# A change to a kernel

A Trainium2 kernel in raw Bass for eight cores. Each change is traced through the code before it is run; then its result is given, and at the end why.

## The inputs

From the reference program:

~~~python
kernel_name = 'mk_sandwich_d1_jaxref_1024_737a38'
~~~

The reference program's inputs, by name, type and shape, before any split over the cores:

~~~text
L0_attn_x: float32 [8, 4096, 1024]
L0_attn_ln1_g: float32 [1024]
L0_attn_ln1_b: float32 [1024]
L0_attn_ln2_g: float32 [1024]
L0_attn_ln2_b: float32 [1024]
L0_attn_Wq: float32 [1024, 1024]
L0_attn_bq: float32 [1024]
L0_attn_Wk: float32 [1024, 1024]
L0_attn_bk: float32 [1024]
L0_attn_Wv: float32 [1024, 1024]
L0_attn_bv: float32 [1024]
L0_attn_Wi: float32 [1024, 1]
L0_attn_bi: float32 [1]
L0_attn_Wf: float32 [1024, 1]
L0_attn_bf: float32 [1]
L0_attn_Wo: float32 [1024, 1024]
L0_attn_bo: float32 [1024]
L0_attn_W1: float32 [1024, 3072]
L0_attn_b1: float32 [3072]
L0_attn_W2: float32 [3072, 1024]
L0_attn_b2: float32 [1024]
L0_ffn_fc1_A: float32 [256, 1024, 64]
L0_ffn_fc1_B: float32 [256, 64, 4096]
L0_ffn_fc2_A: float32 [256, 4096, 64]
L0_ffn_fc2_B: float32 [256, 64, 1024]
L0_ffn_fc1_logits: float32 [256]
L0_ffn_fc2_logits: float32 [256]
~~~

## The kernel

This version passes the check below. Parts that the changes do not touch are left out, as marked.

~~~python
import numpy as np
import ml_dtypes
from contextlib import ExitStack
import concourse.bass as bass
import concourse.mybir as mybir
from concourse.bass_utils import run_bass_kernel_spmd
F32 = mybir.dt.float32
BF16 = mybir.dt.bfloat16
U32 = mybir.dt.uint32
AF = mybir.ActivationFunctionType
ALU = mybir.AluOpType
AX = mybir.AxisListType
f32 = np.float32
S, D, NT = 4096, 1024, 32
HA = 3072
FF = 4096
NEXP, RK, TOPK = 256, 64, 32
EPS = 1e-5
NG = 8
FILL0, PER = 3, 5
SET_LOG, SET_EXP, SET_GELU = "natural_log_exp_and_others", "exp_and_others", "gelu_apprx_tanh_and_others"
class Count:
    def __init__(self, sem):
        self.sem = sem
        self.n = 0
    def up(self):
        self.n += 1
        return self.sem, 1
    def now(self):
        return self.sem, self.n
def build_program():
    nc = bass.Bass("TRN2", target_bir_lowering=False)
    st = ExitStack()
    def din(name, shape, dt=F32):
        return nc.dram_tensor(name, shape, dt, kind="ExternalInput").ap()
    def dint(name, shape, dt=F32):
        return nc.dram_tensor(name, shape, dt).ap()
    def sb(name, shape, dt=F32):
        return st.enter_context(nc.sbuf_tensor(name, shape, dt))[:, :]
    def ps(name, cols, dt=F32):
        return st.enter_context(nc.psum_tensor(name, [128, cols], dt))[:, :]
    def sem(name):
        return st.enter_context(nc.semaphore(name))
    def sems(name, n):
        return [sem(f"{name}_{p}") for p in range(n)]
    x_d = din("x", [S, D])
    wv_d = din("wv", [D, D])
    wo_d = din("wo", [D, D])
    wfi_d = din("wfi", [128, 16])
    w1a_d = din("w1a", [D, HA])
    w2a_d = din("w2a", [HA, D])
    bv_d = din("bv", [1, D])
    bo_d = din("bo", [1, D])
# ... lines 54 to 69 left out
    out_d = nc.dram_tensor("out", [S, D], F32, kind="ExternalOutput").ap()
# ... lines 71 to 78 left out
    H = sb("H", [128, 16384], BF16)
    HT = sb("HT", [128, 4096], BF16)
    HH = sb("HH", [128, 4096], BF16)
    X = sb("X", [128, 8192], BF16)
    Y = sb("Y", [128, 4096], BF16)
# ... lines 84 to 111 left out
    ylt = sb("ylt", [128, 1])
    powc = sb("powc", [128, 1])
    C = ps("C", 1024)
    VO = ps("VO", 1024)
    N = ps("N", 1024)
    M = ps("M", 512)
    T = ps("T", 1024, BF16)
    def fv(region, o, cols):
        return region[:, o:o + 2 * cols].bitcast(F32)
    blk = [W1[:, b * 8192:(b + 1) * 8192] for b in range(3)]
    resw = [W2[:, h * 8192:(h + 1) * 8192] for h in range(2)]
    stg = [fv(W2, 16384 + s * 1024, 512) for s in range(8)] + [fv(W1, 16384 + s * 1024, 512) for s in range(8)]
    tk = fv(H, 0, 2048)
    z = [fv(H, p * 2048, 1024) for p in range(2)]
    bvb, bob = fv(H, 4096, 1024), fv(H, 6144, 1024)
    rst = fv(H, 8192, 1024)
    wst = [H[:, 10240 + s * 512:10752 + s * 512] for s in range(4)]
    xr = [fv(H, 12288 + p * 2048, 1024) for p in range(2)]
    vt = [Y[:, p * 1024:(p + 1) * 1024] for p in range(2)]
    rbf = Y[0:1, 2048:3072]
    Lm = [fv(Y, 3072 + p * 256, 128) for p in range(2)]
    Eb = Y[:, 3584:3712]
    sc = [Y[:, 3712 + p * 128:3840 + p * 128] for p in range(2)]
    brow = Y[0:1, 3968:4096]
    xs = [fv(X, s * 2048, 1024) for s in range(4)]
    hh = [HH[:, i * 1024:(i + 1) * 1024] for i in range(4)]
    hT = [HT[:, c * 512:(c + 1) * 512] for c in range(8)]
    mh = [H[:, j * 512:(j + 1) * 512] for j in range(24)]
    pr = [fv(H, 12288 + s * 1024, 512) for s in range(2)]
    b2b = fv(H, 14336, 1024)
    xbr = [fv(E2, p * 2048, 1024) for p in range(2)]
    xrr = [fv(E2, 4096 + p * 2048, 1024) for p in range(2)]
    y = [fv(Y, p * 2048, 1024) for p in range(2)]
    gh = [H[:, j * 512:(j + 1) * 512] for j in range(32)]
    xn3 = xs[0:2]
    x1r = xs[2:4]
    BK = [C[:, 0:512], C[:, 512:1024], M[:, :]]
    YP = [VO, N]
    def wv_b(c):
        return E1[:, c * 1024:(c + 1) * 1024]
    def wo_b(c):
        return E2[:, c * 1024:(c + 1) * 1024]
    def w1a_piece(n):
        o = (8192, 12288, 16384, 20480, 0, 4096)[n]
        return W1[:, o:o + 4096]
    def w1a(j, c):
        return w1a_piece(j // 4)[:, c * 512 + (j % 4) * 128:c * 512 + (j % 4 + 1) * 128]
    def w2a_piece(q):
        o = (16384, 0, 8192)[q]
        return W2[:, o:o + 8192]
    def w2a(fb, n):
        return w2a_piece(fb // 8)[:, (fb % 8) * 1024 + n * 512:(fb % 8) * 1024 + (n + 1) * 512]
    def w1c_piece(n):
        return W1[:, n * 4096:(n + 1) * 4096] if n < 6 else E1[:, (n - 6) * 4096:(n - 5) * 4096]
    def w1c(j, c):
        return w1c_piece(j // 4)[:, c * 512 + (j % 4) * 128:c * 512 + (j % 4 + 1) * 128]
    def w2c_piece(q):
        return W2[:, q * 8192:(q + 1) * 8192] if q < 3 else E2
    def w2c(fb, n):
        return w2c_piece(fb // 8)[:, (fb % 8) * 1024 + n * 512:(fb % 8) * 1024 + (n + 1) * 512]
    def composed(j):
        k, b = j // 8, j % 8
        if k < 8:
            return w1c_d[:, k * 4096 + b * 512:k * 4096 + (b + 1) * 512]
        fb, n = (k - 8) * 4 + b % 4, b // 4
        return w2c_d[:, fb * 1024 + n * 512:fb * 1024 + (n + 1) * 512]
    def fills(t):
        if t < FILL0 or t > 30:
            return [None] * 5
        if t < 19:
            return [(t - FILL0) * 5 + b for b in range(5)]
        return [80 + (t - 19) * 4 + b for b in range(4)] + [None]
    def slot(u):
        if u < 32:
            return u % 16, u // 16 + 1
        return u % 8, 2 + (u - 32) // 8 + 1
    def ln_source(v):
        if v < 32:
            return x_d[v * 128:(v + 1) * 128, :]
        if v < 64:
            return xb_d[(v - 32) * 128:(v - 31) * 128, :]
        return x1_d[(v - 64) * 128:(v - 63) * 128, :]
    def rows(t_d, u):
        return t_d[u * 128:(u + 1) * 128, :]
    s_ct = sem("s_ct")
    s_cc = sem("s_cc")
    s_bb = sem("s_bb")
    s_wv, s_wo, s_wfi = sem("s_wv"), sem("s_wo"), sem("s_wfi")
    s_dve, s_act = sem("s_dve"), sem("s_act")
    s_tkp, s_tkv, s_tka = sem("s_tkp"), sem("s_tkv"), sem("s_tka")
    s_idx = sem("s_idx")
    s_stg, s_blk, s_cst = sems("s_stg", 16), sems("s_blk", 3), sems("s_cst", 4)
    s_scl, s_cmm, s_cev = sem("s_scl"), sem("s_cmm"), sem("s_cev")
    s_x = sems("s_x", 4)
    s_var, s_rs, s_hh = sem("s_var"), sem("s_rs"), sem("s_hh")
    s_tr, s_te = sem("s_tr"), sem("s_te")
    s_fi, s_zg, s_ln, s_lg = sem("s_fi"), sem("s_zg"), sem("s_ln"), sem("s_lg")
    s_L, s_d, s_E, s_dec, s_sc = sem("s_L"), sem("s_d"), sem("s_E"), sem("s_dec"), sem("s_sc")
    s_m, s_den, s_n = sem("s_m"), sem("s_den"), sem("s_n")
    s_xr, s_xs = sems("s_xr", 2), sems("s_xs", 2)
    s_xin, s_xb = sem("s_xin"), sem("s_xb")
    s_v, s_vt, s_o, s_z, s_th = sem("s_v"), sem("s_vt"), sem("s_o"), sem("s_z"), sem("s_th")
    s_st, s_rst, s_rbf = sem("s_st"), sem("s_rst"), sem("s_rbf")
    s_w1a, s_w2a = sems("s_w1a", 6), sems("s_w2a", 3)
    s_b2b = sem("s_b2b")
    s_mm1, s_p, s_lr, s_mh, s_mm2 = sem("s_mm1"), sem("s_p"), sem("s_lr"), sem("s_mh"), sem("s_mm2")
    s_xbr, s_xrr, s_xb2 = sems("s_xbr", 2), sems("s_xrr", 2), sem("s_xb2")
    s_y, s_yv, s_yr, s_x1 = sem("s_y"), sem("s_yv"), sem("s_yr"), sem("s_x1")
    s_x1s = sems("s_x1s", 2)
    s_w1c, s_w2c = sems("s_w1c", 8), sems("s_w2c", 4)
    s_x3, s_v3, s_r3, s_h3 = sems("s_x3", 2), sem("s_v3"), sem("s_r3"), sem("s_h3")
    s_t3, s_e3 = sem("s_t3"), sem("s_e3")
    s_mm3, s_ge, s_mm4 = sem("s_mm3"), sem("s_ge"), sem("s_mm4")
    s_ov, s_or, s_oy, s_out = sem("s_ov"), sem("s_or"), sem("s_oy"), sem("s_out")
    s_x1r, s_os = sems("s_x1r", 2), sems("s_os", 2)
    dv, ac = Count(s_dve), Count(s_act)
    lrb, gt, osc = tk[:, 0:512], tk[:, 512:1536], tk[:, 1536:1664]
    pair, rk, gm, nm = tk[:, 1664:1672], tk[:, 1680:1684], tk[:, 1684:1686], tk[:, 1686:1688]
    em, mk, emm, tot = tk[:, 1688:1692], tk[:, 1692:1696], tk[:, 1696:1700], tk[:, 1700:1704]
    ssum, sinv = tk[:, 1704:1706], tk[:, 1706:1708]
    slots, rsel, idf = tk[0:32, 1712:1716], tk[0:32, 1728:1792], tk[:, 1792:1824]
    lrow, ctk, sel = rst[0:1, 0:512], tk[:, 1828:1867], tk[0:32, 1872:2016]
    lcol, iota32, kvals, r64 = ctk[:, 0:4], ctk[:, 4:36], ctk[:, 36:38], ctk[:, 38:39]
    hsel, qsel = sel[:, 0:128], sel[:, 128:144]
    with nc.Block() as block:
        @block.sync
        def _(e):
            def load_x(v):
                if v >= 4:
                    e.wait_ge(s_hh, v - 3)
                if 32 <= v < 64:
                    u = v - 32
                    e.wait_ge(s_xs[u % 2], 16 * (u // 2 + 1))
                if v >= 64:
                    u = v - 64
                    e.wait_ge(s_x1s[u % 2], 16 * (u // 2 + 1))
                e.dma_start(xs[v % 4], ln_source(v)).then_inc(s_x[v % 4], 16)
            def load_xr(t):
                if t >= 2:
                    e.wait_ge(s_xs[t % 2], 16 * (t // 2))
                e.dma_start(xr[t % 2], rows(x_d, t)).then_inc(s_xr[t % 2], 16)
            def store_composed(j):
                if j is not None:
                    e.wait_ge(s_cev, j + 1)
                    e.dma_start(composed(j), wst[j % 4]).then_inc(s_cst[j % 4], 16)
            def load_res(u):
                p = u % 2
                if u >= 2:
                    e.wait_ge(s_x1, u - 1)
                e.dma_start(xbr[p], rows(xb_d, u)).then_inc(s_xbr[p], 16)
                e.dma_start(xrr[p], rows(x_d, u)).then_inc(s_xrr[p], 16)
            for out, in_ in ((lrow, lrow_d), (c_ones, onesq_d), (ctk, ctk_d), (sel, sel_d)):
                e.dma_start(out, in_).then_inc(s_ct, 16)
            for v in range(4):
                load_x(v)
            e.dma_start(bfi, bfi_d.partition_broadcast(128)).then_inc(s_cc, 16)
            for out, in_ in ((c_idb, idb_d), (gb, gb_d), (c_tri, tri_d), (c_mstr, mstr_d),
                             (c_onesb, onesb_d), (b1c, b1c_d)):
                e.dma_start(out, in_).then_inc(s_cc, 16)
            e.dma_start(bvb, bv_d.partition_broadcast(128)).then_inc(s_bb, 16)
            e.dma_start(bob, bo_d.partition_broadcast(128)).then_inc(s_bb, 16)
            load_xr(0)
            load_xr(1)
            for v in range(4, 8):
                load_x(v)
            for t in range(NT):
                fl = fills(t)
                q, G = t % 4, t // 4
                store_composed(fl[0])
                e.wait_ge(s_xb, t + 1)
                e.dma_start(rows(xb_d, t), xr[t % 2]).then_inc(s_xs[t % 2], 16)
                for f in fl[1:5]:
                    store_composed(f)
                if t == 1:
                    for i in range(4):
                        load_x(8 + i)
                elif t > 1 and q < 2 and G + 2 <= 9:
                    for i in range(2):
                        load_x(4 * (G + 2) + 2 * q + i)
                if t + 2 < NT:
                    load_xr(t + 2)
            for p in range(2):
                e.wait_ge(s_xs[p], 16 * (NT // 2))
            e.dma_start(b2b, b2a_d.partition_broadcast(128)).then_inc(s_b2b, 16)
            e.wait_ge(s_z, 2 * NT)
            load_res(0)
            load_res(1)
            for p in range(4):
                e.wait_ge(s_cst[p], 16 * 32)
            for n in (6, 7):
                e.dma_start(w1c_piece(n), w1c_d[:, n * 4096:(n + 1) * 4096]).then_inc(s_w1c[n], 16)
            for g in range(NG):
                if g + 2 <= 8:
                    for i in range(4):
                        load_x(32 + 4 * (g + 2) + i)
                if g == 7:
                    e.wait_ge(s_mm1, 24 * NG)
                    for n in range(6):
                        e.dma_start(w1c_piece(n), w1c_d[:, n * 4096:(n + 1) * 4096]).then_inc(s_w1c[n], 16)
                for i in range(4):
                    u = 4 * g + i
                    e.wait_ge(s_x1, u + 1)
                    e.dma_start(rows(x1_d, u), y[u % 2]).then_inc(s_x1s[u % 2], 16)
                    if u + 2 < NT:
                        load_res(u + 2)
            e.wait_ge(s_mm2, NT)
            for q in range(4):
                e.dma_start(w2c_piece(q), w2c_d[:, q * 8192:(q + 1) * 8192]).then_inc(s_w2c[q], 16)
            def load_x3(v):
                if v < 6:
                    e.wait_ge(s_hh, 68)
                else:
                    e.wait_ge(s_h3, v - 5)
                e.dma_start(xn3[v % 2], rows(x1_d, v)).then_inc(s_x3[v % 2], 16)
            def load_x1r(u):
                if u < 2:
                    e.wait_ge(s_hh, 68)
                else:
                    e.wait_ge(s_out, u - 1)
                e.dma_start(x1r[u % 2], rows(x1_d, u)).then_inc(s_x1r[u % 2], 16)
            for p in range(2):
                e.wait_ge(s_x1s[p], 16 * (NT // 2))
            load_x3(4)
            load_x3(5)
            load_x1r(0)
            load_x1r(1)
            for g in range(NG):
                for i in range(4):
                    if 4 * g + 6 + i < NT:
                        load_x3(4 * g + 6 + i)
                for i in range(4):
                    u = 4 * g + i
                    e.wait_ge(s_out, u + 1)
                    e.dma_start(rows(out_d, u), y[u % 2]).then_inc(s_os[u % 2], 16)
                    if u + 2 < NT:
                        load_x1r(u + 2)
            for p in range(2):
                e.wait_ge(s_os[p], 16 * (NT // 2))
        @block.gpsimd
        def _(e):
            def gather_res(w, half, q0=0, q1=16):
                for q in range(q0, q1):
                    u = w * 32 + half * 16 + q
                    p, uses = slot(u)
                    if u >= 32:
                        e.wait_ge(s_scl, max(u - 7, 32))
                    elif u >= 16:
                        e.wait_ge(s_scl, u - 15)
                    e.indirect_dma_start(stg[p], None, a1t_d if w == 0 else b2t_d,
                                         bass.IndirectOffsetOnAxis(idx[:, w * 16 + q:w * 16 + q + 1], 0),
                                         element_offset=half * 512).then_inc(s_stg[p], 16)
            def gather_blk(k):
                w = k // 8
                if k == 2:
                    e.wait_ge(s_scl, 32)
                for q in range(16):
                    if k == 9:
                        if q % 4 == 0:
                            e.wait_ge(s_cmm, 56 + q // 4)
                    elif k >= 2 and q % 2 == 0 and k + q > 2:
                        e.wait_ge(s_cmm, 8 * (k - 2) + q // 2)
                    e.indirect_dma_start(blk[k % 3][:, q * 512:(q + 1) * 512], None, b1t_d if w == 0 else a2t_d,
                                         bass.IndirectOffsetOnAxis(idx[:, w * 16 + q:w * 16 + q + 1], 0),
                                         element_offset=(k % 8) * 512).then_inc(s_blk[k % 3], 16)
            e.memset(powc, -0.5)
            e.wait_ge(s_x[1], 16)
            for c in range(8):
                e.dma_start(wv_b(c), rows(wv_d, c)).then_inc(s_wv, 16)
            e.dma_start(wfi, wfi_d).then_inc(s_wfi, 16)
            for c in range(8):
                e.dma_start(wo_b(c), rows(wo_d, c)).then_inc(s_wo, 16)
            e.wait_ge(s_idx, 1)
            gather_res(0, 0)
            gather_blk(0)
            gather_res(0, 1)
            for k in range(1, 9):
                gather_blk(k)
            gather_res(1, 0, 0, 8)
            gather_blk(9)
            gather_res(1, 0, 8, 16)
            gather_res(1, 1)
            for k in range(10, 12):
                gather_blk(k)
            def load_w1a(n):
                e.dma_start(w1a_piece(n).rearrange("p (c f) -> p c f", c=8),
                            w1a_d.rearrange("(c p) f -> p c f", p=128)[:, :, n * 512:(n + 1) * 512]
                            ).then_inc(s_w1a[n], 16)
            def load_w2a(q):
                e.dma_start(w2a_piece(q).rearrange("p (c f) -> p c f", c=8),
                            w2a_d.rearrange("(c p) f -> p c f", p=128)[:, q * 8:(q + 1) * 8, :]
                            ).then_inc(s_w2a[q], 16)
            e.wait_ge(s_scl, 64)
            load_w2a(0)
            for k in range(12, 16):
                gather_blk(k)
            e.wait_ge(s_cmm, 8 * 14)
            load_w1a(0)
            load_w1a(1)
            e.wait_ge(s_cmm, 8 * 15)
            load_w1a(2)
            load_w1a(3)
            e.wait_ge(s_cmm, 8 * 16)
            load_w1a(4)
            load_w1a(5)
            load_w2a(1)
            load_w2a(2)
            e.wait_ge(s_b2b, 16)
            for u in range(NT):
                p = u % 2
                e.wait_ge(s_xbr[p], 16 * (u // 2 + 1))
                e.tensor_tensor(xbr[p], xbr[p], b2b, op=ALU.add).then_inc(s_xb2, 1)
            def norm3(v):
                e.wait_ge(s_v3, v - 3)
                e.tensor_tensor(rs1[v % 2][:, 0:1], lnt[:, v % 2:v % 2 + 1], powc, op=ALU.pow).then_inc(s_r3, 1)
            for g in range(NG):
                for i in range(4):
                    v = 4 * (g + 1) + i
                    if v < NT:
                        norm3(v)
                for i in range(4):
                    u = 4 * g + i
                    e.wait_ge(s_ov, u + 1)
                    e.tensor_tensor(yrs[u % 2], ylt if u % 2 == 0 else lnt[:, 4:5], powc, op=ALU.pow).then_inc(s_or, 1)
        @block.tensor
        def _(e):
            e.wait_ge(s_ct, 16 * 4)
            e.matmul(C[:, 0:512], c_ones[0:1, :], lrow, start=True, stop=True).then_inc(s_tkp, 1)
            e.wait_ge(s_tkv, 1)
            e.matmul(C[:, 512:516], c_ones, emm, start=True, stop=True).then_inc(s_tkp, 1)
            e.wait_ge(s_tkv, 2)
            for w in range(2):
                for c in range(2):
                    k = 2 * w + c
                    mm = e.matmul(C[0:32, 520 + 2 * w:522 + 2 * w], osc[:, k * 32:(k + 1) * 32],
                                  pair[:, 2 * k:2 * k + 2], start=(c == 0), stop=(c == 1))
            mm.then_inc(s_tkp, 1)
            e.wait_ge(s_tkv, 3)
            e.matmul(C[:, 576:640], hsel, rsel, start=True, stop=True).then_inc(s_tkp, 1)
            def transposes(L, p):
                if p == 0:
                    e.wait_ge(s_hh, 4 * L + 4)
                if L + p > 0:
                    e.wait_ge(s_te, 4 * L + p)
                for c2 in range(2):
                    for i in range(4):
                        tr = e.transpose(T[:, c2 * 512 + i * 128:c2 * 512 + (i + 1) * 128],
                                         hh[i][:, (2 * p + c2) * 128:(2 * p + c2 + 1) * 128], c_idb)
                tr.then_inc(s_tr, 1)
            def gates(G):
                e.wait_ge(s_te, 4 * G + 4)
                if G >= 1:
                    e.wait_ge(s_dec, 4 * G)
                for i in range(4):
                    for c in range(8):
                        mm = e.matmul(M[:, 2 * i:2 * i + 2], hT[c][:, i * 128:(i + 1) * 128],
                                      wfi[:, 2 * c:2 * c + 2], start=(c == 0), stop=(c == 7))
                mm.then_inc(s_fi, 1)
            def value(t):
                e.wait_ge(s_te, 4 * (t // 4) + 4)
                if t == 1:
                    e.wait_ge(s_z, 2)
                if t >= 2:
                    e.wait_ge(s_rst, t - 1)
                for n in range(2):
                    for c in range(8):
                        mm = e.matmul(VO[:, n * 512:(n + 1) * 512], hT[c][:, (t % 4) * 128:(t % 4 + 1) * 128],
                                      wv_b(c)[:, n * 512:(n + 1) * 512], start=(c == 0), stop=(c == 7))
                    mm.then_inc(s_v, 1)
            def ogate(t):
                for n in range(2):
                    e.wait_ge(s_vt, 2 * t + 1 + n)
                    for c in range(8):
                        mm = e.matmul(VO[:, n * 512:(n + 1) * 512], hT[c][:, (t % 4) * 128:(t % 4 + 1) * 128],
                                      wo_b(c)[:, n * 512:(n + 1) * 512], start=(c == 0), stop=(c == 7))
                    mm.then_inc(s_o, 1)
            def decays(t):
                e.wait_ge(s_L, t + 1)
                if t == 0:
                    e.wait_ge(s_zg, 1)
                else:
                    e.wait_ge(s_rst, t)
                e.matmul(M[:, 128:256], Lm[t % 2], c_tri, start=True, stop=True).then_inc(s_d, 1)
            def att_main(t):
                e.wait_ge(s_sc, t + 1)
                e.wait_ge(s_vt, 2 * t + 2)
                e.wait_ge(s_dec, t + 1)
                e.wait_ge(s_zg, min((t + 1) // 4 + 1, 8))
                if t >= 1:
                    e.wait_ge(s_n, t)
                last = t == 0
                e.matmul(N[:, 0:512], sc[t % 2], vt[t % 2][:, 0:512], start=True, stop=last)
                e.matmul(N[:, 512:1024], sc[t % 2], vt[t % 2][:, 512:1024], start=True, stop=last)
                mm = e.matmul(M[:, 8:9], sc[t % 2], c_onesb, start=True, stop=last)
                if t >= 1:
                    e.wait_ge(s_rbf, t)
                    e.matmul(M[:, 8:9], brow, rbd[0:1, :], start=False, stop=True)
                    e.matmul(N[:, 0:512], brow, rbf[:, 0:512], start=False, stop=True)
                    mm = e.matmul(N[:, 512:1024], brow, rbf[:, 512:1024], start=False, stop=True)
                mm.then_inc(s_m, 1)
            def att_state(t):
                e.wait_ge(s_z, 2 * (t + 2))
                e.wait_ge(s_den, t + 1)
                col = sc[t % 2][:, 127:128]
                e.matmul(VO[0:1, 0:512], col, vt[t % 2][:, 0:512], start=True, stop=True)
                e.matmul(VO[0:1, 512:1024], col, vt[t % 2][:, 512:1024], start=True, stop=True)
                e.matmul(M[0:1, 9:10], col, c_onesb, start=True, stop=True).then_inc(s_st, 1)
            def compose(j):
                if j is None:
                    return
                k, b = j // 8, j % 8
                if b == 0:
                    e.wait_ge(s_blk[k % 3], 256 * (k // 3 + 1))
                if b == 0 or b == 4:
                    e.wait_ge(s_scl, 32 * (k // 8) + 16 * (b // 4 + 1))
                if j >= 2:
                    e.wait_ge(s_cev, j - 1)
                for q in range(16):
                    if k < 8:
                        l = resw[b // 4][:, q * 512 + (b % 4) * 128:q * 512 + (b % 4 + 1) * 128]
                        r = blk[k % 3][:, q * 512:(q + 1) * 512]
                    else:
                        l = blk[k % 3][:, q * 512 + (b % 4) * 128:q * 512 + (b % 4 + 1) * 128]
                        r = resw[b // 4][:, q * 512:(q + 1) * 512]
                    mm = e.matmul(C[:, (j % 2) * 512:(j % 2 + 1) * 512], l, r, start=(q == 0), stop=(q == 15))
                mm.then_inc(s_cmm, 1)
            def hidden(g, j):
                jj = 24 * g + j
                if g == 0 and j % 4 == 0:
                    e.wait_ge(s_w1a[j // 4], 16)
                if jj >= 3:
                    e.wait_ge(s_p, jj - 2)
                elif jj == 2:
                    e.wait_ge(s_den, NT)
                else:
                    e.wait_ge(s_cev, 127 + jj)
                for c in range(8):
                    mm = e.matmul(BK[jj % 3], w1a(j, c), hT[c], start=(c == 0), stop=(c == 7))
                mm.then_inc(s_mm1, 1)
            e.wait_ge(s_cc, 16 * 7)
            for p in range(4):
                transposes(0, p)
            e.wait_ge(s_wfi, 16)
            gates(0)
            e.wait_ge(s_wv, 16 * 8)
            value(0)
            decays(0)
            e.wait_ge(s_wo, 16 * 8)
            ogate(0)
            for t in range(NT):
                fl = fills(t)
                q, G = t % 4, t // 4
                if q == 3 and G + 1 < 8:
                    gates(G + 1)
                if t + 1 < NT:
                    value(t + 1)
                compose(fl[0])
                if t == NT - 1:
                    e.wait_ge(s_te, 4 * 8 + 4)
                    hidden(0, 0)
                    hidden(0, 1)
                att_main(t)
                if t + 1 < NT:
                    ogate(t + 1)
                if q == 2:
                    transposes(G + 1, 0)
                compose(fl[1])
                if q == 2:
                    transposes(G + 1, 1)
                compose(fl[2])
                if q == 2:
                    transposes(G + 1, 2)
                if t + 1 < NT:
                    att_state(t)
                compose(fl[3])
                if q == 2:
                    transposes(G + 1, 3)
                if t + 1 < NT:
                    decays(t + 1)
                compose(fl[4])
            for g in range(NG):
                e.wait_ge(s_te, 4 * (8 + g) + 4)
                for j in range(2 if g == 0 else 0, 24):
                    hidden(g, j)
                for i in range(4):
                    u = 4 * g + i
                    if u >= 2:
                        e.wait_ge(s_y, u - 1)
                    elif u == 1:
                        e.wait_ge(s_n, NT)
                    else:
                        e.wait_ge(s_rst, NT - 1)
                    for fb in range(24):
                        if i == 0:
                            e.wait_ge(s_mh, 24 * g + fb + 1)
                        if u == 0 and fb % 8 == 0:
                            e.wait_ge(s_w2a[fb // 8], 16)
                        if fb == 8:
                            transposes(9 + g, i)
                        for n in range(2):
                            mm = e.matmul(YP[u % 2][:, n * 512:(n + 1) * 512], mh[fb][:, i * 128:(i + 1) * 128],
                                          w2a(fb, n), start=(fb == 0), stop=(fb == 23))
                    mm.then_inc(s_mm2, 1)
            def transposes3(L, p):
                if p == 0:
                    e.wait_ge(s_h3, 4 * L)
                if L > 1 or p > 0:
                    e.wait_ge(s_e3, 4 * (L - 1) + p)
                for c2 in range(2):
                    for i in range(4):
                        tr = e.transpose(T[:, c2 * 512 + i * 128:c2 * 512 + (i + 1) * 128],
                                         hh[i][:, (2 * p + c2) * 128:(2 * p + c2 + 1) * 128], c_idb)
                tr.then_inc(s_t3, 1)
            e.wait_ge(s_te, 4 * 16 + 4)
            e.wait_ge(s_p, 24 * NG)
            for g in range(NG):
                if g >= 1:
                    e.wait_ge(s_e3, 4 * g)
                for j in range(32):
                    jj = 32 * g + j
                    if g == 0 and j % 4 == 0:
                        e.wait_ge(s_w1c[j // 4], 16)
                    if jj >= 3:
                        e.wait_ge(s_ge, jj - 2)
                    for c in range(8):
                        mm = e.matmul(BK[jj % 3], w1c(j, c), hT[c], start=(c == 0), stop=(c == 7))
                    mm.then_inc(s_mm3, 1)
                for i in range(4):
                    u = 4 * g + i
                    if u >= 2:
                        e.wait_ge(s_oy, u - 1)
                    else:
                        e.wait_ge(s_y, NT - 1 + u)
                    for fb in range(32):
                        if i == 0:
                            e.wait_ge(s_ge, 32 * g + fb + 1)
                        if u == 0 and fb % 8 == 0:
                            e.wait_ge(s_w2c[fb // 8], 16)
                        if fb == 8 and g + 1 < NG:
                            transposes3(g + 1, i)
                        for n in range(2):
                            mm = e.matmul(YP[u % 2][:, n * 512:(n + 1) * 512], gh[fb][:, i * 128:(i + 1) * 128],
                                          w2c(fb, n), start=(fb == 0), stop=(fb == 31))
                    mm.then_inc(s_mm4, 1)
        @block.vector
        def _(v):
            def bn(xt, st6, out2):
                v.bn_stats(st6[:, 0:6], xt[:, 0:512]).then_inc(*dv.up())
                v.bn_stats(st6[:, 6:12], xt[:, 512:1024]).then_inc(*dv.up())
                v.wait_ge(*dv.now())
                return v.bn_aggr(out2, st6)
            def stats(k):
                L, i = k // 4, k % 4
                v.wait_ge(s_x[k % 4], 16 * (k // 4 + 1))
                if k >= 1:
                    v.wait_ge(s_var, k)
                bn(xs[k % 4], bst, mv[L % 3][:, 2 * i:2 * i + 2]).then_inc(s_var, 1)
            def hhat(k):
                L, i = k // 4, k % 4
                if i == 0:
                    v.wait_ge(s_rs, L + 1)
                    if L >= 1:
                        v.wait_ge(s_tr, 4 * L)
                    if L < 8:
                        v.scalar_tensor_tensor(nmr[L % 3], mv[L % 3].rearrange("p (i k) -> p i k", k=2)[:, :, 0],
                                               -1.0, rs0[L % 3], op0=ALU.mult, op1=ALU.mult)
                v.tensor_scalar(hh[i], xs[i], mv[L % 3][:, 2 * i:2 * i + 1], rs1[L % 3][:, i:i + 1],
                                op0=ALU.subtract, op1=ALU.mult).then_inc(s_hh, 1)
            v.wait_ge(s_ct, 16 * 4)
            v.wait_ge(s_tkp, 1)
            v.tensor_copy(lrb, C[:, 0:512]).then_inc(*dv.up())
            v.wait_ge(*dv.now())
            for k in range(4):
                w = k // 2
                v.tensor_scalar(gt[:, k * 256:(k + 1) * 256], lrb[:, w * 256:(w + 1) * 256], lcol[:, k:k + 1], None,
                                op0=ALU.is_gt).then_inc(*dv.up())
            v.reduce_max(gm, lrb.rearrange("p (w f) -> p w f", w=2), axis=AX.X).then_inc(*dv.up())
            v.wait_ge(*dv.now())
            v.tensor_scalar(nm, gm, -1.0, None, op0=ALU.mult).then_inc(s_tka, 1)
            v.reduce_sum(rk, gt.rearrange("p (k f) -> p k f", k=4), axis=AX.X).then_inc(*dv.up())
            v.wait_ge(*dv.now())
            v.tensor_scalar(mk, rk, float(TOPK), None, op0=ALU.is_lt).then_inc(*dv.up())
            v.wait_ge(*dv.now())
            stats(0)
# ... lines 695 to 730 left out
            def gates_z(G):
                v.wait_ge(s_fi, G + 1)
                if G >= 1:
                    v.wait_ge(s_ln, G)
                v.tensor_tensor(zg, M[:, 0:8], bfi, op=ALU.add).then_inc(s_zg, 1)
            def gates_log(G):
                v.wait_ge(s_ln, G + 1)
                v.wait_ge(s_zg, G + 1)
                v.scalar_tensor_tensor(lg[G % 2], zg, 0.0, lgb, op0=ALU.min, op1=ALU.subtract).then_inc(s_lg, 1)
                v.wait_ge(s_lg, G + 1)
            def decay_rows(t):
                G, i = t // 4, t % 4
                if t >= 2:
                    v.wait_ge(s_d, t - 1)
                v.tensor_scalar(Lm[t % 2], c_mstr, lg[G % 2][:, 2 * i:2 * i + 1], None, op0=ALU.mult).then_inc(s_L, 1)
            def value(t):
                if t >= 2:
                    v.wait_ge(s_st, t - 1)
                for n in range(2):
                    v.wait_ge(s_v, 2 * t + n + 1)
                    v.tensor_tensor(vt[t % 2][:, n * 512:(n + 1) * 512], VO[:, n * 512:(n + 1) * 512],
                                    bvb[:, n * 512:(n + 1) * 512], op=ALU.add).then_inc(s_vt, 1)
            def ogate(t):
                if t >= 2:
                    v.wait_ge(s_xb, t - 1)
                for n in range(2):
                    v.wait_ge(s_o, 2 * t + n + 1)
                    v.tensor_tensor(z[t % 2][:, n * 512:(n + 1) * 512], VO[:, n * 512:(n + 1) * 512],
                                    bob[:, n * 512:(n + 1) * 512], op=ALU.add).then_inc(s_z, 1)
            def scores(t):
                v.wait_ge(s_E, t + 1)
                if t >= 2:
                    v.wait_ge(s_st, t - 1)
                v.tensor_tensor(sc[t % 2], Eb, c_tri, op=ALU.mult).then_inc(s_sc, 1)
            def attend(t):
                v.wait_ge(s_m, t + 1)
                v.tensor_scalar(den[:, 0:1], M[:, 8:9], 2.0, 2e-6, op0=ALU.mult, op1=ALU.add).then_inc(s_den, 1)
                v.wait_ge(s_den, t + 1)
                v.reciprocal(den[:, 1:2], den[:, 0:1]).then_inc(*dv.up())
                v.wait_ge(s_th, t + 1)
                v.scalar_tensor_tensor(z[t % 2], z[t % 2], 1.0, N, op0=ALU.add, op1=ALU.mult).then_inc(s_n, 1)
                v.wait_ge(s_n, t + 1)
                v.wait_ge(*dv.now())
                v.wait_ge(s_xin, t + 1)
                v.scalar_tensor_tensor(xr[t % 2], z[t % 2], den[:, 1:2], xr[t % 2],
                                       op0=ALU.mult, op1=ALU.add).then_inc(s_xb, 1)
            def state(t):
                v.wait_ge(s_st, t + 1)
                v.wait_ge(s_dec, t + 1)
                if t == 0:
                    v.tensor_copy(rst[0:1, :], VO[0:1, :]).then_inc(*dv.up())
                    v.tensor_copy(rsd[0:1, :], M[0:1, 9:10]).then_inc(s_rst, 1)
                else:
                    dc = dcy[0:1, t % 2:t % 2 + 1]
                    v.scalar_tensor_tensor(rst[0:1, :], rst[0:1, :], dc, VO[0:1, :],
# ... lines 786 to 831 left out
            def row_sum(u):
                p = u % 2
                v.wait_ge(s_mm2, u + 1)
                v.wait_ge(s_xb2, u + 1)
                if u >= 2:
                    v.wait_ge(s_x1s[p], 16 * (u // 2))
                v.tensor_tensor(y[p], YP[p], xbr[p], op=ALU.add).then_inc(s_y, 1)
                v.wait_ge(s_y, u + 1)
                if u >= 1:
                    v.wait_ge(s_yv, u)
                bn(y[p], yst, ymv[p]).then_inc(s_yv, 1)
            def row_out(u):
                p = u % 2
                v.wait_ge(s_yr, u + 1)
                v.tensor_scalar(y[p], y[p], ymv[p][:, 0:1], yrs[p], op0=ALU.subtract, op1=ALU.mult).then_inc(*dv.up())
                v.wait_ge(*dv.now())
                v.wait_ge(s_xrr[p], 16 * (u // 2 + 1))
                v.tensor_tensor(y[p], y[p], xrr[p], op=ALU.add).then_inc(s_x1, 1)
# ... lines 850 to 865 left out
            def stats3(k):
                v.wait_ge(s_x3[k % 2], 16 * ((k - 4) // 2 + 1))
                bn(xn3[k % 2], bst, mv[0][:, 2 * (k % 2):2 * (k % 2) + 2]).then_inc(*dv.up())
                v.wait_ge(*dv.now())
                v.tensor_scalar(lnt[:, k % 2:k % 2 + 1], mv[0][:, 2 * (k % 2) + 1:2 * (k % 2) + 2], EPS, None,
                                op0=ALU.add).then_inc(s_v3, 1)
            def hhat3(k):
                L, i = k // 4, k % 4
                v.wait_ge(s_r3, k - 3)
                if i == 0:
                    if L >= 2:
                        v.wait_ge(s_t3, 4 * (L - 1))
                    else:
                        v.wait_ge(s_tr, 68)
                v.tensor_scalar(hh[i], xn3[k % 2], mv[0][:, 2 * (k % 2):2 * (k % 2) + 1], rs1[k % 2][:, 0:1],
                                op0=ALU.subtract, op1=ALU.mult).then_inc(s_h3, 1)
            def columns3(L, p):
                v.wait_ge(s_t3, 4 * (L - 1) + p + 1)
                v.tensor_copy(HT[:, p * 1024:(p + 1) * 1024], T).then_inc(s_e3, 1)
            def out_stats(u):
                p = u % 2
                v.wait_ge(s_mm4, u + 1)
                bn(YP[p], yst, ymv[p]).then_inc(*dv.up())
                v.wait_ge(*dv.now())
                v.tensor_scalar(ylt if p == 0 else lnt[:, 4:5], ymv[p][:, 1:2], EPS, None, op0=ALU.add).then_inc(s_ov, 1)
            def out_rows(u):
                p = u % 2
                v.wait_ge(s_or, u + 1)
                if u >= 2:
                    v.wait_ge(s_os[p], 16 * (u // 2))
                else:
                    v.wait_ge(s_x1s[p], 16 * (NT // 2))
                v.tensor_scalar(y[p], YP[p], ymv[p][:, 0:1], yrs[p], op0=ALU.subtract, op1=ALU.mult).then_inc(s_oy, 1)
                v.wait_ge(s_oy, u + 1)
                v.wait_ge(s_x1r[p], 16 * (u // 2 + 1))
                v.tensor_tensor(y[p], y[p], x1r[p], op=ALU.add).then_inc(s_out, 1)
# ... lines 902 to 914 left out
        def _(a):
# ... lines 916 to 920 left out
            def scale(u):
                w, half, q = u // 32, u // 16 % 2, u % 16
                if w == 1 and q == 0:
                    a.wait_ge(s_cmm, 60 if half == 0 else 64)
                p, uses = slot(u)
                a.wait_ge(s_stg[p], 16 * uses)
                a.activation(resw[half][:, q * 512:(q + 1) * 512], stg[p], AF.Copy,
                             scale=s_all[:, w * 16 + q:w * 16 + q + 1]).then_inc(s_scl, 1)
            def evacuate(j):
# ... lines 930 to 932 left out
                if j >= 4:
                    a.wait_ge(s_cst[j % 4], 16 * (j // 4))
                a.activation(wst[j % 4], C[:, (j % 2) * 512:(j % 2 + 1) * 512], AF.Copy).then_inc(s_cev, 1)
                if j < 3:
# ... lines 937 to 941 left out
            def rstd(L):
                a.wait_ge(s_var, 4 * L + 4)
                var = mv[L % 3].rearrange("p (i k) -> p i k", k=2)[:, :, 1]
                a.activation(lnt[:, 0:4], var, AF.Ln, bias=f32(EPS)).then_inc(*ac.up())
                if L < 8:
                    a.activation(lnt[:, 4:8], var, AF.Ln, scale=f32(1.0 + EPS), bias=f32(EPS * EPS)).then_inc(*ac.up())
                    a.wait_ge(*ac.now())
                    a.activation(rs0[L % 3], lnt[:, 0:4], AF.Exp, scale=f32(-0.5)).then_inc(*ac.up())
                    a.activation(rs1[L % 3], lnt[:, 4:8], AF.Exp, scale=f32(-0.5)).then_inc(s_rs, 1)
                else:
                    a.wait_ge(*ac.now())
                    a.activation(rs1[L % 3], lnt[:, 0:4], AF.Exp, scale=f32(-0.5)).then_inc(s_rs, 1)
            def columns(L, p):
                o = 0 if L < 8 else 16
                a.wait_ge(s_tr, 4 * L + p + 1)
                for c2 in range(2):
                    c = 2 * p + c2
                    if L < 16:
                        i = a.activation(hT[c], T[:, c2 * 512:(c2 + 1) * 512], AF.Identity,
                                         scale=gb[:, o + c:o + c + 1], bias=gb[:, o + 8 + c:o + 9 + c])
                    else:
                        i = a.activation(hT[c], T[:, c2 * 512:(c2 + 1) * 512], AF.Copy)
                i.then_inc(s_te, 1)
            def gates_log(G):
                a.wait_ge(s_zg, G + 1)
                if G >= 1:
                    a.wait_ge(s_lg, G)
                a.activation(lga, zg, AF.Abs).then_inc(*ac.up())
                a.wait_ge(*ac.now())
                a.activation(lga, lga, AF.Exp, scale=f32(-1.0)).then_inc(*ac.up())
                a.wait_ge(*ac.now())
                a.activation(lgb, lga, AF.Ln, bias=f32(1.0)).then_inc(s_ln, 1)
# ... lines 974 to 987 left out
            def x_norm(t):
                L, i = t // 4, t % 4
                a.wait_ge(s_hh, 4 * L + 1)
                a.wait_ge(s_xr[t % 2], 16 * (t // 2 + 1))
                a.activation(xr[t % 2], xr[t % 2], AF.Identity, scale=rs0[L % 3][:, i:i + 1],
                             bias=nmr[L % 3][:, i:i + 1]).then_inc(s_xin, 1)
            def tanh(t):
                a.wait_ge(s_z, 2 * t + 2)
                a.activation(z[t % 2], z[t % 2], AF.Tanh, scale=f32(0.5)).then_inc(s_th, 1)
# ... lines 997 to 1039 left out
            def y_rstd(u):
                p = u % 2
                a.wait_ge(s_yv, u + 1)
                if u >= 2:
                    a.wait_ge(s_x1, u - 1)
                a.activation(ylt, ymv[p][:, 1:2], AF.Ln, bias=f32(EPS)).then_inc(*ac.up())
                a.wait_ge(*ac.now())
                a.activation(yrs[p], ylt, AF.Exp, scale=f32(-0.5)).then_inc(s_yr, 1)
            a.preload_act_table_set(SET_LOG)
            def square(jj):
                a.wait_ge(s_lr, jj + 1)
                a.activation(mh[jj % 24], pr[jj % 2], AF.Square).then_inc(s_mh, 1)
            a.wait_ge(s_xs[0], 16 * (NT // 2))
            for p in range(4):
                a.wait_ge(s_cst[p], 16 * 32)
            for g in range(NG):
                for j in range(24):
# ... lines 1057 to 1081 left out
def _host_common(inputs):
# ... lines 1083 to 1088 left out
    return {
# ... lines 1090 to 1097 left out
        "bfi": np.ascontiguousarray(np.tile(bfi, 4).reshape(1, 8).astype(np.float32)),
# ... lines 1099 to 1118 left out
def kernel(**inputs):
    _ = (inputs["L0_attn_Wq"], inputs["L0_attn_bq"],
         inputs["L0_attn_Wk"], inputs["L0_attn_bk"])
    x = np.asarray(inputs["L0_attn_x"], dtype=np.float32)
    common = _host_common(inputs)
    nc = build_program()
    in_maps = [dict(common, x=np.ascontiguousarray(x[c])) for c in range(8)]
    res = run_bass_kernel_spmd(nc, in_maps, core_ids=list(range(8)))
    return np.stack([np.asarray(res.results[c]["out"]) for c in range(8)], axis=0)
~~~

## The check

Each version is built for the chip and then run in the instruction-level simulator with its race detector on. The run must end, and the outputs must be finite and agree with the reference within bounds. A version can fail by a data race, a semaphore race, a deadlock, NaN or inf, wrong values, a read of memory that it has not written, or a refusal by the build. The simulator fills memory that was never written with NaN and refuses most reads of bytes that still belong to an earlier tile.

## Change 1, to the kernel above

~~~diff
--- before.py
+++ after.py
@@ -268,9 +268,11 @@
             for out, in_ in ((c_idb, idb_d), (gb, gb_d), (c_tri, tri_d), (c_mstr, mstr_d),
                              (c_onesb, onesb_d), (b1c, b1c_d)):
                 e.dma_start(out, in_).then_inc(s_cc, 16)
+            e.wait_ge(s_x[3], 16)
             e.dma_start(bvb, bv_d.partition_broadcast(128)).then_inc(s_bb, 16)
             e.dma_start(bob, bo_d.partition_broadcast(128)).then_inc(s_bb, 16)
             load_xr(0)
+            e.wait_ge(s_wv, 16 * 8)
             load_xr(1)
             for v in range(4, 8):
                 load_x(v)
@@ -357,6 +359,9 @@
                         e.wait_ge(s_scl, max(u - 7, 32))
                     elif u >= 16:
                         e.wait_ge(s_scl, u - 15)
+                    if q >= q0 + 4:
+                        pp, pu = slot(u - 4)
+                        e.wait_ge(s_stg[pp], 16 * pu)
                     e.indirect_dma_start(stg[p], None, a1t_d if w == 0 else b2t_d,
                                          bass.IndirectOffsetOnAxis(idx[:, w * 16 + q:w * 16 + q + 1], 0),
                                          element_offset=half * 512).then_inc(s_stg[p], 16)
@@ -370,16 +375,25 @@
                             e.wait_ge(s_cmm, 56 + q // 4)
                     elif k >= 2 and q % 2 == 0 and k + q > 2:
                         e.wait_ge(s_cmm, 8 * (k - 2) + q // 2)
+                    if q >= 4:
+                        e.wait_ge(s_blk[k % 3], 256 * (k // 3) + 16 * (q - 3))
                     e.indirect_dma_start(blk[k % 3][:, q * 512:(q + 1) * 512], None, b1t_d if w == 0 else a2t_d,
                                          bass.IndirectOffsetOnAxis(idx[:, w * 16 + q:w * 16 + q + 1], 0),
                                          element_offset=(k % 8) * 512).then_inc(s_blk[k % 3], 16)
             e.memset(powc, -0.5)
             e.wait_ge(s_x[1], 16)
-            for c in range(8):
-                e.dma_start(wv_b(c), rows(wv_d, c)).then_inc(s_wv, 16)
             e.dma_start(wfi, wfi_d).then_inc(s_wfi, 16)
             for c in range(8):
+                if c >= 3:
+                    e.wait_ge(s_wv, 16 * (c - 2))
+                e.dma_start(wv_b(c), rows(wv_d, c)).then_inc(s_wv, 16)
+            for c in range(8):
+                if c < 3:
+                    e.wait_ge(s_wv, 16 * (c + 6))
+                else:
+                    e.wait_ge(s_wo, 16 * (c - 2))
                 e.dma_start(wo_b(c), rows(wo_d, c)).then_inc(s_wo, 16)
+            e.wait_ge(s_wo, 16 * 6)
             e.wait_ge(s_idx, 1)
             gather_res(0, 0)
             gather_blk(0)
@@ -393,13 +407,17 @@
             for k in range(10, 12):
                 gather_blk(k)
             def load_w1a(n):
-                e.dma_start(w1a_piece(n).rearrange("p (c f) -> p c f", c=8),
-                            w1a_d.rearrange("(c p) f -> p c f", p=128)[:, :, n * 512:(n + 1) * 512]
-                            ).then_inc(s_w1a[n], 16)
+                for c in range(8):
+                    if c >= 4:
+                        e.wait_ge(s_w1a[n], 16 * (c - 3))
+                    e.dma_start(w1a_piece(n)[:, c * 512:(c + 1) * 512],
+                                rows(w1a_d, c)[:, n * 512:(n + 1) * 512]).then_inc(s_w1a[n], 16)
             def load_w2a(q):
-                e.dma_start(w2a_piece(q).rearrange("p (c f) -> p c f", c=8),
-                            w2a_d.rearrange("(c p) f -> p c f", p=128)[:, q * 8:(q + 1) * 8, :]
-                            ).then_inc(s_w2a[q], 16)
+                for b in range(8):
+                    if b >= 3:
+                        e.wait_ge(s_w2a[q], 16 * (b - 2))
+                    e.dma_start(w2a_piece(q)[:, b * 1024:(b + 1) * 1024],
+                                rows(w2a_d, 8 * q + b)).then_inc(s_w2a[q], 16)
             e.wait_ge(s_scl, 64)
             load_w2a(0)
             for k in range(12, 16):
@@ -537,7 +555,7 @@
             def hidden(g, j):
                 jj = 24 * g + j
                 if g == 0 and j % 4 == 0:
-                    e.wait_ge(s_w1a[j // 4], 16)
+                    e.wait_ge(s_w1a[j // 4], 16 * 8)
                 if jj >= 3:
                     e.wait_ge(s_p, jj - 2)
                 elif jj == 2:
@@ -604,7 +622,7 @@
                         if i == 0:
                             e.wait_ge(s_mh, 24 * g + fb + 1)
                         if u == 0 and fb % 8 == 0:
-                            e.wait_ge(s_w2a[fb // 8], 16)
+                            e.wait_ge(s_w2a[fb // 8], 16 * 8)
                         if fb == 8:
                             transposes(9 + g, i)
                         for n in range(2):
~~~

### Trace

1. The diff, hunk by hunk.
 - sync: a wait `s_x[3] >= 16` is added before the `bvb`/`bob` loads, and a wait `s_wv >= 128` before `load_xr(1)`.
 - `gather_res`: from the fifth gather of a call, a wait on `s_stg` of the gather four back.
 - `gather_blk`: from q = 4, a wait on `s_blk[k % 3]` at `256 * (k // 3) + 16 * (q - 3)`.
 - gpsimd start: `wfi` moves ahead of `wv`. `wv` waits on `s_wv` at 16*(c-2). `wo` waits on `s_wv`, then `s_wo`. `s_wo >= 96` comes before `s_idx`.
 - `load_w1a`, `load_w2a`: one DMA becomes eight, with waits on `s_w1a[n]` and `s_w2a[q]` inside the eight.
 - PE: both consumer waits rise from 16 to 128.

2. Sync waits. `s_x[3]` takes an increment from `load_x(3)`, already issued. The next one on it is `load_x(7)`, issued later on the same engine after this wait. One DMA is in flight on that semaphore, so 16 has one meaning. Can `s_wv >= 128` hang? gpsimd reaches the `wv` loads after `s_x[1] >= 16`, and `load_x(1)` is issued before either new wait. The `wv` loads need nothing later from sync. The count 128 is the full total of eight DMAs. Both waits are live and exact.

3. `gather_res`, `pp, pu = slot(u - 4)`.
 - Call (0, 0): q = 4 gives u = 4, slot(0) = (0, 1), wait `s_stg[0] >= 16`. Only gather 0 has been issued on it.
 - Middle, call (0, 1): u = 20, slot(16) = (0, 2), wait 32. Gather 16 was issued after `s_scl >= 1`, and the ACT `scale(0)` waited for 16 on that slot, so gather 0 has landed. 32 can only mean gather 16.
 - Call (1, 0, 8, 16): q = 12, u = 44, slot(40) = (0, 4), wait 64. Slot 0 serves u = 0, 16, 32, 40; gather 40 waited for `s_scl >= 33`, so 32 was consumed.
 - Last: u = 63, slot(59) = (3, 6), wait 96: u = 3, 19, 35, 43, 51, 59 make six.
 Each slot has its own semaphore with one DMA outstanding. These waits are sound.

4. Do the split weight loads write the same bytes? Piece n column `c*512..` receives rows c*128+p, columns n*512..: the old rearrange put the same data there. `w2a_piece(q)[:, b*1024..]` receives rows (8q+b)*128+p, which is the old block q*8+b. The consumer waits at 128 cover all eight DMAs of each semaphore (n = 0..5, q = 0..2). Any cast stays on gpsimd, where the Trainium skill allows it. Data and totals agree.

5. Moved `wfi`: its semaphore `s_wfi` still has one DMA, and PE waits 16 before `gates(0)`. Nothing else depended on its place.

6. The `wv` throttle: `if c >= 3: e.wait_ge(s_wv, 16 * (c - 2))`, and every `wv` DMA does `.then_inc(s_wv, 16)`. At c = 3 the DMAs for c = 0, 1, 2 are issued and the wait is for 16. Question: which increment meets it? The intended answer is DMA 0. The Trainium skill's DMA page says that DMAs through one engine or queue are not ordered in completion, that each runs on up to 16 SDMA engines finishing independently, and that two DMAs in flight on one semaphore can fill each other's count. So 16 can be met by DMA 0, by DMA 1, or by parts of several. Does another line order the three? The lines between them on gpsimd are plain `dma_start` calls; no wait on 0 comes before 1 or 2 is issued. At c = 7 the wait is 80 with seven issued: again any five-DMA equivalent satisfies it. The suspicion stays open for these waits.

7. The `wo` part: c = 0 waits `s_wv >= 96` with eight issued (ambiguous); c = 2 waits 128, a full total. From c = 3, `s_wo >= 16` with `wo` 0..2 in flight, and then `e.wait_ge(s_wo, 16 * 6)` after all eight: the same form.

8. `gather_blk`, k = 0: q = 4 waits `s_blk[0] >= 16` with gathers 0..3 in flight, no order among them. q = 15 waits 192 with fifteen issued. For k = 3 the base 256 is certain: at q = 0 the wait `s_cmm >= 8` implies that PE passed `s_blk[0] >= 256`. Yet 256 + 16 at q = 4 has four candidates. For k = 15, base 1280, the same. `load_w1a` c = 4 waits 16 with four in flight; `load_w2a` b = 3 waits 16 with three.

9. Does any data rest on these partial waits? `blk` consumers wait 256 multiples in `compose`; `wv`, `wo`, `w1a`, `w2a` consumers wait 128. The partial waits only pace the issue, so no bytes are read early, and values and memory order stay as before. The problem is confined to the meaning of the waits. The printed DMA waits of the earlier code either take a full total of what was issued (`s_cc` 16*7, `s_ct` 16*4, `s_wv` 16*8) or use a semaphore per slot (`s_x`, `s_xs`, `s_stg`, `s_cst`), so none of those has the form found here.

10. Deadlock: each partial wait is at most the sum of already issued DMAs (c = 7: 80 of 112; blk q = 15: 192 of 240), so all are reached. The `s_stg` waits added inside `gather_res` do not need ACT. gpsimd blocks longer before `s_idx`, but the gathers follow that point anyway. No cycle appears. No new memory is named, so reads of unwritten bytes do not arise.

11. Weighing. Totals, addresses and liveness hold. The remaining fault is that waits on a shared DMA semaphore at intermediate counts can be met by different increments; the first on the gpsimd queue is `s_wv >= 16` at c = 3. It exists on every schedule. The doubt is whether the detector regards DMAs of one queue as ordered in completion; the Trainium skill says they are not. A semaphore race is forecast at the `wv` loads.

Verdict before the run: it fails with a semaphore race (chance of passing: 27 in 100).

### Result

The version failed with a semaphore race.

~~~text
SemaphoreRace: Pool (I-987) waits for semaphore $103 s_wv >= 16, which can be met by Pool (I-984) (incremented it to 16) and also by Pool (I-986) (incremented it to 48): on hardware the wait may pass after either.
~~~

## Trying a fix

Step 6: `s_wv >= 16` at c = 3 is met by I-984 (to 16) or I-986 (to 48), among `wv` loads 0 to 2. Steps 7 and 8 name the same slip elsewhere. Each pacing wait must count every increment issued so far; batching supplies that without new semaphores.

~~~diff
--- before.py
+++ after.py
@@ -376,6 +376,6 @@
                     elif k >= 2 and q % 2 == 0 and k + q > 2:
                         e.wait_ge(s_cmm, 8 * (k - 2) + q // 2)
-                    if q >= 4:
-                        e.wait_ge(s_blk[k % 3], 256 * (k // 3) + 16 * (q - 3))
+                    if q in (4, 8, 12):
+                        e.wait_ge(s_blk[k % 3], 256 * (k // 3) + 16 * q)
                     e.indirect_dma_start(blk[k % 3][:, q * 512:(q + 1) * 512], None, b1t_d if w == 0 else a2t_d,
                                          bass.IndirectOffsetOnAxis(idx[:, w * 16 + q:w * 16 + q + 1], 0),
@@ -385,14 +385,14 @@
             e.dma_start(wfi, wfi_d).then_inc(s_wfi, 16)
             for c in range(8):
-                if c >= 3:
-                    e.wait_ge(s_wv, 16 * (c - 2))
+                if c in (3, 6):
+                    e.wait_ge(s_wv, 16 * c)
                 e.dma_start(wv_b(c), rows(wv_d, c)).then_inc(s_wv, 16)
             for c in range(8):
-                if c < 3:
-                    e.wait_ge(s_wv, 16 * (c + 6))
-                else:
-                    e.wait_ge(s_wo, 16 * (c - 2))
+                if c == 0:
+                    e.wait_ge(s_wv, 16 * 8)
+                elif c in (3, 6):
+                    e.wait_ge(s_wo, 16 * c)
                 e.dma_start(wo_b(c), rows(wo_d, c)).then_inc(s_wo, 16)
-            e.wait_ge(s_wo, 16 * 6)
+            e.wait_ge(s_wo, 16 * 8)
             e.wait_ge(s_idx, 1)
             gather_res(0, 0)
@@ -409,12 +409,12 @@
             def load_w1a(n):
                 for c in range(8):
-                    if c >= 4:
-                        e.wait_ge(s_w1a[n], 16 * (c - 3))
+                    if c == 4:
+                        e.wait_ge(s_w1a[n], 16 * c)
                     e.dma_start(w1a_piece(n)[:, c * 512:(c + 1) * 512],
                                 rows(w1a_d, c)[:, n * 512:(n + 1) * 512]).then_inc(s_w1a[n], 16)
             def load_w2a(q):
                 for b in range(8):
-                    if b >= 3:
-                        e.wait_ge(s_w2a[q], 16 * (b - 2))
+                    if b in (3, 6):
+                        e.wait_ge(s_w2a[q], 16 * b)
                     e.dma_start(w2a_piece(q)[:, b * 1024:(b + 1) * 1024],
                                 rows(w2a_d, 8 * q + b)).then_inc(s_w2a[q], 16)
~~~

Every pacing wait now asks for the full total already issued on its semaphore, and the next increment follows the wait, so no count has two sources. At most three or four paced DMAs of a group remain in flight. Consumer totals stay 128 and multiples of 256, so none can starve. The added waits need only issued DMAs, so no cycle arises. The remaining risk is a second fault in lines left out or hidden by the first report. Chance of passing: 90 in 100.

The patched version passed the check.

The patched version passed; it was not run on a chip. The patch cures the fault: every pacing wait it touches asks for the full issued total. It gives up the sliding window, since each such wait drains its semaphore's loads before the next is issued. "must count every increment issued so far" is too strong: an increment that the wait leaves out is also safe when it is ordered after the increments that the wait counts. A semaphore per in-flight slot, as `s_stg` has, would keep the window. No run tested the `s_wo`, `s_blk`, `s_w1a` and `s_w2a` hunks alone.

## Why change 1 failed

The rule comes from the DMA page of the Trainium skill: DMAs on one queue are not ordered in completion, and two in flight on one semaphore can fill each other's count. The kernel before the change waited on `s_wv` only for `16 * 8`, the full total, which has one meaning.

On a chip the wait could truly pass early. By the printed code that only loosens the pacing: the PE waits for 128 on `s_wv` and `s_wo`, multiples of 256 on `s_blk`, and 128 on the `w1a` and `w2a` semaphores before reading, so no operand is read early (not run).

The trace in hindsight. The forecast was right, and step 6 decided it. The recount agrees: 80 against seven issued at c = 7, 192 against 240 at q = 15, six uses of slot 3 by u = 59. The result settles step 11's doubt whether the detector treats these DMAs of one queue as ordered in completion: it does not. The partial waits on `s_wo`, `s_blk`, `s_w1a` and `s_w2a` in steps 7 and 8 have the same form, are not named by the message, and are gone from the patched version.

To carry over. When a change throttles DMAs by waiting for a partial count, count the DMAs in flight on that semaphore at the wait: unless the wait asks for everything issued so far, or every DMA that it leaves out was issued only after a wait showed that the counted ones had landed, give each in-flight slot its own semaphore.
